# A change to a kernel

A Trainium2 kernel in Tile for eight cores. Each change is traced through the code before it is run; then its result is given, and at the end why.

## The inputs

From the reference program:

~~~python
kernel_name = 'mk_prb_d1_jaxref_r8_367c42'
_drawn_inputs = setup_float32
def setup_float32(seed: int=0):
    np.random.seed(seed)
    _w = jnp.asarray
    def _L0_attn_setup():
        import jax, jax.numpy as jnp
        import numpy as np
        EMBED_DIM = 128
        NUM_HEADS = 16
        D_K = EMBED_DIM // NUM_HEADS
        B, T = (4, 256)
        key = jax.random.key(0)
        k_x, k_wqkv, k_wo = jax.random.split(key, 3)
        x = jax.random.normal(k_x, (B, T, EMBED_DIM), dtype=jnp.float32)
        std = np.sqrt(2.0 / EMBED_DIM).astype(np.float32)
        W_qkv = jax.random.normal(k_wqkv, (EMBED_DIM, 3 * EMBED_DIM), dtype=jnp.float32) * std
        b_qkv = jnp.zeros((3 * EMBED_DIM,), dtype=jnp.float32)
        W_o = jax.random.normal(k_wo, (EMBED_DIM, EMBED_DIM), dtype=jnp.float32) * std
        b_o = jnp.zeros((EMBED_DIM,), dtype=jnp.float32)
        return {'x': x, 'W_qkv': W_qkv, 'b_qkv': b_qkv, 'W_o': W_o, 'b_o': b_o}
    _L0_attn_in = _L0_attn_setup()
    def _L0_ffn_setup():
        import jax, jax.numpy as jnp
        import numpy as np
        B, S, D, F, E, K = (2, 256, 128, 256, 8, 2)
        key = jax.random.key(0)
        ks = jax.random.split(key, 5)
        scale = 0.02
        return {'x': jax.random.normal(ks[0], (B, S, D), dtype=jnp.float32), 'Wg': jax.random.normal(ks[1], (E, D), dtype=jnp.float32) * scale, 'W1': jax.random.normal(ks[2], (E, F, D), dtype=jnp.float32) * scale, 'W2': jax.random.normal(ks[3], (E, F, D), dtype=jnp.float32) * scale, 'W3': jax.random.normal(ks[4], (E, D, F), dtype=jnp.float32) * scale}
    _L0_ffn_in = _L0_ffn_setup()
    _d = {'L0_attn_x': _L0_attn_in['x'], 'L0_attn_W_qkv': _L0_attn_in['W_qkv'], 'L0_attn_b_qkv': _L0_attn_in['b_qkv'], 'L0_attn_W_o': _L0_attn_in['W_o'], 'L0_attn_b_o': _L0_attn_in['b_o'], 'L0_ffn_Wg': _L0_ffn_in['Wg'], 'L0_ffn_W1': _L0_ffn_in['W1'], 'L0_ffn_W2': _L0_ffn_in['W2'], 'L0_ffn_W3': _L0_ffn_in['W3']}
    _x0 = _d['L0_attn_x']
    _d['L0_attn_x'] = jax.random.normal(jax.random.fold_in(jax.random.key(0), 1), (4, 512, 128), dtype=_x0.dtype)
    del _x0
    return _d
def setup_float32(seed=0):
    import zlib
    import numpy as np
    out = dict(_drawn_inputs(seed))
    spreads = {'L0_attn_b_qkv': (0.0, 0.1), 'L0_attn_b_o': (0.0, 0.345)}
    factors = {'L0_ffn_Wg': 8.0, 'L0_ffn_W1': 8.0, 'L0_ffn_W2': 8.0, 'L0_ffn_W3': 8.0}
    for name, (base, spread) in spreads.items():
        noise = np.random.default_rng([zlib.crc32(name.encode()), seed]).standard_normal(out[name].shape)
        drawn = base * np.exp(spread * noise) if base else spread * noise
        out[name] = jnp.asarray(drawn.astype(out[name].dtype))
    for name, factor in factors.items():
        out[name] = (out[name] * factor).astype(out[name].dtype)
    return out
def setup_inputs():
    return {k: jnp.asarray(v).astype(jnp.bfloat16) for k, v in setup_float32(0).items()}
~~~

## The kernel

This version passes the check below. Lines that stand in the diff are not repeated here, as marked.

~~~python
import ml_dtypes
import numpy as np
import concourse.bass as bass
from concourse import mybir
from concourse.kernels.custom_comms.operand import get_peer_info
from concourse.libnrt import ArmIdentity, TRN2_NUM_CORES_PER_NODE
BF = mybir.dt.bfloat16
F32 = mybir.dt.float32
I32 = mybir.dt.int32
ACT = mybir.ActivationFunctionType
ALU = mybir.AluOpType
AX = mybir.AxisListType
ENG = mybir.EngineType
T, D, H, DK, E, F = 512, 128, 16, 8, 8, 256
NEG = -1.0e30
SCALE = float(DK) ** -0.5
SUM_LO, SUM_HI = 1.0e-18, 1.0e18
N_ARMS = 4 * TRN2_NUM_CORES_PER_NODE
def input_shard_spec():
    every = ("core_a", "core_b", "hbm")
    return {
        "L0_attn_x": (("core_a", "core_b"), None, None),
        "L0_ffn_W1": (every, None, None),
        "L0_ffn_W2": (every, None, None),
        "L0_ffn_W3": (every, None, None),
    }
def _chip(arm):
    first = int(arm) // 8 * 8
    cores = [ArmIdentity(k, n=N_ARMS) for k in range(first, first + 8)]
    return [c.pa for c in sorted(cores, key=lambda c: c.logical % 8)]
# ... lines 31 to 52 stand in the diff
    x = ins["L0_attn_x"]
    wqkv, bqkv = ins["L0_attn_W_qkv"], ins["L0_attn_b_qkv"]
    wo, bo = ins["L0_attn_W_o"], ins["L0_attn_b_o"]
    wg, w1, w2, w3 = ins["L0_ffn_Wg"], ins["L0_ffn_W1"], ins["L0_ffn_W2"], ins["L0_ffn_W3"]
    out = outs[0]
    cb_np, hmx_np, tri_np = _constants()
    cb_d = nc.inline_tensor(cb_np.astype(ml_dtypes.bfloat16), name="const_cb")
    hmx_d = nc.inline_tensor(hmx_np.astype(ml_dtypes.bfloat16), name="const_hm")
    tri_d = nc.inline_tensor(tri_np.astype(ml_dtypes.bfloat16), name="const_tri")
    with (
        tc.sbuf_pool(name="sb", bufs=1) as sb,
        tc.psum_pool(name="ps", bufs=2) as ps,
        tc.psum_pool(name="ms", bufs=3) as ms,
        tc.psum_pool(name="ps1", bufs=1) as ps1,
        nc.allow_low_precision(reason="bf16 operands"),
# ... lines 68 to 99 stand in the diff
        nc.vector.memset(eps[:], 1e-5)
        ones = sb.tile([128, 128], BF, name="ones")
# ... lines 102 to 119 stand in the diff
            bank[:], lhsT=zero[:, 0:128], rhs=zero[:], start=True, stop=False, skip_group_check=True,
        )
        def after(ins, first):
            tc.add_manual_dep(
                ins.ins, first.ins.name,
                mybir.DependencyInfo(mybir.DependencyClass.NoSync, mybir.DependencyReason.DATA),
                reason="psum group order",
            )
# ... lines 128 to 211 stand in the diff
            for h in range(H):
                accumulate(
                    av[:, a, h, :], av0, P[:, j, h, 2 * a : 2 * a + 2, :].rearrange("p t i -> p (t i)"),
                    vaug[:, j, h, :],
                )
        rs = sb.tile([128, 2, H], F32, name="rs")
        at = sb.tile([128, 2, H, DK], BF, name="at")
        good = sb.tile([128, 2, H], BF, name="good")
        def normalize():
            nc.vector.reciprocal(rs[:], av[:, :, :, DK])
            nc.vector.tensor_tensor(
                at[:], av[:, :, :, 0:DK], rs[:].unsqueeze(3).to_broadcast([128, 2, H, DK]), op=ALU.mult
            )
        atT = sb.tile([128, 2, 128], BF, name="atT")
        xr = sb.tile([128, 2, D], F32, name="xr")
# ... lines 227 to 233 stand in the diff
            for a in range(2):
# ... lines 235 to 246 stand in the diff
        dm = sb.tile([128, 2], F32, name="dm")
# ... lines 248 to 279 stand in the diff
            nc.scalar.activation(e2[:], dm[:], ACT.Exp)
        def weight_steps():
            nc.vector.tensor_scalar(pr[:, :, 0], e2[:], 1.0, None, op0=ALU.add)
            nc.vector.tensor_tensor(
                pick[:], iota.unsqueeze(1).unsqueeze(1).to_broadcast([128, 2, 2, 8]),
                i8f[:].unsqueeze(3).to_broadcast([128, 2, 2, 8]), op=ALU.is_equal,
            )
            yield
            nc.vector.reciprocal(pr[:, :, 0], pr[:, :, 0])
            yield
            nc.vector.tensor_tensor(pr[:, :, 1], pr[:, :, 0], e2[:], op=ALU.mult)
            yield
            nc.vector.tensor_tensor(pick[:], pick[:], pr[:].unsqueeze(3).to_broadcast([128, 2, 2, 8]), op=ALU.mult)
            yield
            nc.vector.tensor_tensor(gate[:], pick[:, :, 0, :], pick[:, :, 1, :], op=ALU.add)
        xe = sb.tile([128, E, 2, 128], BF, name="xe")
        def gate_x(half):
            gb = ms.tile([128, 4, 2, 128], BF, name="gb", tag="ms")
# ... lines 298 to 304 stand in the diff
            )
        wt = sb.tile([128, 6, 128], BF, name="wt")
        wall = sb.tile([128, E, 6, 128], BF, name="wall")
# ... lines 308 to 410 stand in the diff
                for s in range(2):
                    nc.tensor.matmul(
                        h1[:, n, s, :], lhsT=wall[:, 4 * quad + n, s, :], rhs=xoT[:, a, :], start=True, stop=True
                    )
            return h1
        def silu(h1, lo, hi):
            sl = sb.tile([128, hi - lo, 2, 128], BF, name="sl", bufs=6)
            nc.scalar.activation(sl[:], h1[:, lo:hi], ACT.Silu)
            return sl
        def second(a, pair):
            h2 = ms.tile([128, 2, 2, 128], F32, name="h2", tag="ms")
            for n in range(2):
                for s in range(2):
                    e = 2 * pair + n
                    nc.tensor.matmul(
                        h2[:, n, s, :], lhsT=wall[:, e, 2 + s, :], rhs=xe[:, e, a, :], start=True, stop=True
                    )
            return h2
        def hidden(sl, h2):
            hid = sb.tile([128, 2, 2, 128], BF, name="hid", bufs=8)
            nc.vector.tensor_tensor(hid[:], sl, h2[:], op=ALU.mult)
            return hid
# ... lines 433 to 496 stand in the diff
        third(1, 3, hid[1, 3])
        order.__exit__(None, None, None)
        count = nc.values_load(
# ... lines 500 to 505 stand in the diff
                    qs[:].unsqueeze(1), QE[:, bass.ds(hh, 1), :, :].rearrange("p h t i -> p h (t i)")
                )
                for g in range(2):
                    rows = slice(64 * g, 64 * g + 64)
                    for a in range(2):
                        n = 2 * a + 2
                        sf = ps.tile([128, 2, 256], F32, name="sf", tag="sc")
                        nc.tensor.matmul(
                            sf[:, 0 : a + 1].rearrange("q a k -> q (a k)"),
                            lhsT=qs[rows, 128 * a : 128 * a + 128],
                            rhs=KT[g][rows, 0 : 256 * (a + 1)], start=True, stop=True,
                        )
                        sm = sb.tile([128, 2, 256], F32, name="sm", tag="sm")
                        if a:
                            nc.vector.tensor_copy(sm[:, 0, :], sf[:, 0, :])
                        nc.vector.tensor_tensor(
                            sm[:, a, :].unsqueeze(1), sf[:, a, :].unsqueeze(1),
                            tri[:, bass.ds(par, 1), :], op=ALU.add,
                        )
                        mx = sb.tile([128, 1], F32, name="mx", tag="mx")
# ... lines 526 to 540 stand in the diff
                        for j in range(n):
                            nc.tensor.matmul(
                                avf[:], lhsT=pts[:, j, :],
                                rhs=vaug[:, j, bass.ds(hh + 8 * g, 1), :].rearrange("p h d -> p (h d)"),
                                start=j == 0, stop=j == n - 1,
                            )
                        rf = sb.tile([128, 1], F32, name="rf", tag="rf")
                        nc.vector.reciprocal(rf[:], avf[:, DK : DK + 1])
                        nc.vector.tensor_scalar(
                            at[:, a, bass.ds(hh + 8 * g, 1), :].rearrange("p h d -> p (h d)"), avf[:, 0:DK], rf[:],
                            None, op0=ALU.mult,
                        )
# ... lines 553 to 559 stand in the diff
            (arrived,) = cc.sems
            for arm in tc.SwitchCoreId([ENG.Pool], n=N_ARMS):
                rank = arm.logical % 8
                cores = _chip(arm)
                if rank:
                    peer = get_peer_info(arm.pa, cores[0])
                    for a in range(2):
                        cc.remote_dma(
                            recv[:, rank // 2, a, rank % 2, :], o[:, a, :], remote_sem=arrived,
                            pid=peer.peer_pid, routing_id=peer.peer_routing_id,
                            dma_engine_mask=peer.peer_dma_mask,
                        )
                else:
                    cc.wait_entry_barrier(synchronizes=[recv[:]])
                    cc.wait_inc(arrived, 2 * sum(_engines(c, arm.pa) for c in cores[1:]), acquire=[recv[:]])
        ov = out.rearrange("b (a q p) d -> q b a p d", a=2, p=2)
        nc.sync.dma_start(out=ov[:, 0, :, 0, :], in_=o[:])
        nc.scalar.dma_start(out=ov[:, 0, :, 1, :], in_=recv[:, 0, :, 1, :])
        nc.sync.dma_start(
            out=ov[:, 1:4].rearrange("q b a p d -> q (b a) (p d)"),
            in_=recv[:, 1:4].rearrange("q b a p d -> q (b a) (p d)"),
        )
~~~

## The check

Each version is built for the chip and then run in the instruction-level simulator with its race detector on. The run must end, and the outputs must be finite and agree with the reference within bounds. A version can fail by a data race, a semaphore race, a deadlock, NaN or inf, wrong values, a read of memory that it has not written, or a refusal by the build. The simulator fills memory that was never written with NaN and refuses most reads of bytes that still belong to an earlier tile. Tile gives a tile its slot at its first write; tiles of one tag take their slots in the order in which the code first writes them, while other ready work may be reordered; a deadlock over slots is found when the kernel is built.

## Change 1, to the kernel above

~~~diff
--- before.py
+++ after.py
@@ -31,22 +31,17 @@
 def _engines(src, dst):
     return get_peer_info(src, dst).peer_dma_mask.bit_count()
 def _constants():
-    ident = np.eye(128, dtype=np.float32)
     iota = np.tile(np.arange(8, dtype=np.float32), (128, 1))
     hmx = np.zeros((128, 8, 64), np.float32)
     hmx[np.arange(128), (np.arange(128) // DK) % 8, :] = 1.0
-    c = np.arange(2)[:, None, None, None]
-    k = np.arange(64)[None, :, None, None]
-    p = np.arange(2)[None, None, :, None]
-    i = np.arange(64)[None, None, None, :]
-    keep = (2 * k + c <= 2 * i + p).astype(np.float32).reshape(128, 128)
-    q = np.arange(128)[:, None, None, None, None]
-    p = np.arange(2)[None, :, None, None, None]
-    f = np.arange(2)[None, None, :, None, None]
-    c = np.arange(2)[None, None, None, :, None]
-    k = np.arange(64)[None, None, None, None, :]
-    tri = np.where(128 * f + 2 * k + c > 2 * q + p, NEG, 0.0).astype(np.float32).reshape(128, 2, 256)
-    cb = np.concatenate([ident, keep, iota], axis=1)
+    k = np.arange(128)[:, None, None]
+    p = np.arange(2)[None, :, None]
+    i = np.arange(64)[None, None, :]
+    keep = (k <= 2 * i + p).astype(np.float32).reshape(128, 128)
+    q = np.arange(128)[:, None, None]
+    k = np.arange(256)[None, None, :]
+    tri = np.where(k > 2 * q + p, NEG, 0.0).astype(np.float32)
+    cb = np.concatenate([keep, iota], axis=1)
     return cb, hmx, tri
 def kernel(tc, ins, outs):
     nc = tc.nc
@@ -68,32 +63,39 @@
     ):
         order = tc.manual_schedule(engines={ENG.PE, ENG.DVE, ENG.Activation, ENG.Pool})
         order.__enter__()
-        x_sb = sb.tile([128, 2, 2, D], BF, name="x_sb")
-        for a in range(2):
-            nc.sync.dma_start(out=x_sb[:, a], in_=x[0, 256 * a : 256 * a + 256].rearrange("(q c) d -> q c d", c=2))
-        cbt = sb.tile([128, 264], BF, name="cbt")
-        nc.sync.dma_start(out=cbt[:], in_=cb_d[:, :])
-        ident, iota = cbt[:, 0:128], cbt[:, 256:264]
-        keep2 = cbt[:, 128:256].rearrange("k (p i) -> k p i", p=2)
+        x_sb = sb.tile([128, 4, D], BF, name="x_sb")
         wqkv_sb = sb.tile([128, 384], BF, name="wqkv_sb")
+        hmx = sb.tile([128, 8, 64], BF, name="hmx")
+        cbt = sb.tile([128, 136], BF, name="cbt")
+        xq = sb.tile([128, 2, 2, D], BF, name="xq")
+        wn = sb.tile([128, 3, 2, D], BF, name="wn")
+        wo_sb = sb.tile([128, D], BF, name="wo_sb")
+        bo_sb = sb.tile([1, D], BF, name="bo_sb")
+        tri = sb.tile([128, 2, 256], BF, name="tri")
+        nc.sync.dma_start(out=x_sb[:, 0:2], in_=x[0, 0:256].rearrange("(j p) d -> p j d", p=128))
         nc.scalar.dma_start(out=wqkv_sb[:], in_=wqkv[:, :])
-        bqv = sb.tile([128, 2], BF, name="bqv")
-        nc.gpsimd.dma_start(out=bqv[:], in_=bqkv.rearrange("(s p) -> p s", s=3)[:, 0::2])
-        hmx = sb.tile([128, 8, 64], BF, name="hmx")
-        wg_sb = sb.tile([8, D], BF, name="wg_sb")
-        nc.gpsimd.dma_start(out=wg_sb[:], in_=wg[:, :])
-        wn = sb.tile([128, 3, 2, D], BF, name="wn")
-        bo_sb = sb.tile([1, D], BF, name="bo_sb")
-        wo_sb = sb.tile([128, D], BF, name="wo_sb")
-        tri = sb.tile([128, 2, 256], BF, name="tri")
+        nc.scalar.preload_act_table_set("natural_log_exp_and_others")
+        nc.sync.dma_start(out=x_sb[:, 2:4], in_=x[0, 256:512].rearrange("(j p) d -> p j d", p=128))
+        nc.sync.dma_start(out=hmx[:], in_=hmx_d[:, :, :])
         nc.sync.dma_start(out=wn[:, 0], in_=w1[0].rearrange("(p s) d -> p s d", s=2))
         nc.sync.dma_start(out=wn[:, 1], in_=w2[0].rearrange("(p s) d -> p s d", s=2))
         nc.sync.dma_start(out=wn[:, 2].rearrange("d s f -> d (s f)"), in_=w3[0])
-        nc.sync.dma_start(out=hmx[:], in_=hmx_d[:, :, :])
+        nc.sync.dma_start(out=cbt[:], in_=cb_d[:, :])
+        nc.sync.dma_start(
+            out=xq[:].rearrange("q a c d -> q a (c d)"), in_=x[0].rearrange("(a q c) d -> q a (c d)", a=2, c=2)
+        )
         nc.sync.dma_start(out=wo_sb[:], in_=wo[:, :])
         nc.sync.dma_start(out=bo_sb[:], in_=bo[:].rearrange("(o d) -> o d", o=1))
         nc.sync.dma_start(out=tri[:], in_=tri_d[:, :, :])
-        nc.scalar.preload_act_table_set("natural_log_exp_and_others")
+        iota = cbt[:, 128:136]
+        keep2 = cbt[:, 0:128].rearrange("k (p i) -> k p i", p=2)
+        ident = sb.tile([128, 128], BF, name="ident")
+        center = sb.tile([128, 128], BF, name="center")
+        nc.vector.memset(ident[:], 0.0)
+        nc.gpsimd.affine_select(
+            out=ident[:], in_=ident[:], compare_op=ALU.not_equal, fill=1.0, base=0, pattern=[[-1, 128]],
+            channel_multiplier=1,
+        )
         zero = sb.tile([128, 512], BF, name="zero")
         nc.vector.memset(zero[:], 0.0)
         eps = sb.tile([128, 1], F32, name="eps")
@@ -102,18 +104,23 @@
         nc.vector.memset(ones[:], 1.0)
         pid = nc.vector.partition_id()
         par = nc.vector.snap(pid % 2, min_val=0, max_val=1)
+        bqv = sb.tile([128, 2], BF, name="bqv")
+        nc.gpsimd.dma_start(out=bqv[:], in_=bqkv.rearrange("(s p) -> p s", s=3)[:, 0::2])
+        wg_sb = sb.tile([8, D], BF, name="wg_sb")
+        nc.gpsimd.dma_start(out=wg_sb[:], in_=wg[:, :])
         P = sb.tile([128, 4, H, 4, 64], BF, name="P")
         vaug = sb.tile([128, 4, H, DK + 1], BF, name="vaug")
         recv = sb.tile([128, 4, 2, 2, D], BF, name="recv")
         bq = sb.tile([128, 1], F32, name="bq")
         bv = sb.tile([128, 128], BF, name="bv")
         KT = [sb.tile([128, 512], BF, name=f"KT{g}") for g in range(2)]
+        for g in range(2):
+            nc.vector.memset(KT[g][64 - 64 * g : 128 - 64 * g, :], 0.0)
+        nc.vector.tensor_scalar(center[:], ident[:], -1.0 / D, None, op0=ALU.add)
         nc.gpsimd.memset(vaug[:, :, :, DK : DK + 1], 1.0)
-        for g in range(2):
-            nc.gpsimd.memset(KT[g][64 - 64 * g : 128 - 64 * g, :], 0.0)
         nc.gpsimd.memset(P[:, 1, :, 0, :], 0.0)
+        nc.gpsimd.memset(P[:, 3, :, 2, :], 0.0)
         nc.gpsimd.tensor_copy(bq[:], bqv[:, 0:1])
-        nc.gpsimd.memset(recv[:], 0.0)
         bank = ps1.tile([128, 512], F32, name="bank")
         av = bank[:, 0:288].rearrange("p (a h d) -> p a h d", a=2, h=H)
         av0 = nc.tensor.matmul(
@@ -128,84 +135,88 @@
         def accumulate(dst, first, lhsT, rhs):
             m = nc.tensor.matmul(dst, lhsT=lhsT, rhs=rhs, start=False, stop=False, skip_group_check=True)
             after(m, first)
-        def spin(n):
+        def spin(n, w=224):
             for _ in range(n):
-                accumulate(bank[:, 288:512], av0, zero[:, 0:128], zero[:, 0:224])
-        spin(12)
+                accumulate(bank[:, 288 : 288 + w], av0, zero[:, 0:128], zero[:, 0:w])
+        spin(6)
         st = sb.tile([128, 4, 6], F32, name="st")
-        mv = sb.tile([128, 2, 2, 2], F32, name="mv")
-        lnv = sb.tile([128, 2, 2], F32, name="lnv")
-        rstd = sb.tile([128, 2, 2], F32, name="rstd")
-        xn = sb.tile([128, 2, 2, D], BF, name="xn")
-        for a in range(2):
-            for c in range(2):
-                nc.vector.bn_stats(st[:, 2 * a + c, :], x_sb[:, a, c, :])
-            for c in range(2):
-                nc.vector.bn_aggr(mv[:, a, c, :], st[:, 2 * a + c, :])
-            nc.scalar.activation(lnv[:, a, :], mv[:, a, :, 1], ACT.Ln, bias=eps[:])
-            nc.scalar.activation(rstd[:, a, :], lnv[:, a, :], ACT.Exp, scale=-0.5)
-        def apply_norm(a, c):
-            nc.vector.tensor_scalar(
-                xn[:, a, c, :], x_sb[:, a, c, :], mv[:, a, c, 0:1], rstd[:, a, c : c + 1],
-                op0=ALU.subtract, op1=ALU.mult,
-            )
-        xT = sb.tile([128, 4, 128], BF, name="xT")
+        mv = sb.tile([128, 4, 2], F32, name="mv")
+        lnv = sb.tile([128, 4], F32, name="lnv")
+        rstd = sb.tile([128, 4], F32, name="rstd")
+        rsb = sb.tile([128, 4], BF, name="rsb")
+        def stats(a):
+            two = slice(2 * a, 2 * a + 2)
+            for j in (2 * a, 2 * a + 1):
+                nc.vector.bn_stats(st[:, j, :], x_sb[:, j, :])
+            for j in (2 * a, 2 * a + 1):
+                nc.vector.bn_aggr(mv[:, j, :], st[:, j, :])
+        def inverse_std(a):
+            two = slice(2 * a, 2 * a + 2)
+            nc.scalar.activation(lnv[:, two], mv[:, two, 1], ACT.Ln, bias=eps[:])
+            for dst in (rsb, rstd):
+                nc.scalar.activation(dst[:, two], lnv[:, two], ACT.Exp, scale=-0.5)
+        rT = sb.tile([128, 4, 128], BF, name="rT")
+        xro = sb.tile([128, 2, 128], BF, name="xro")
+        rso = sb.tile([128, 2, 128], BF, name="rso")
         xoT = sb.tile([128, 2, 128], BF, name="xoT")
-        tps = [ms.tile([128, 2, 128], BF, name=f"tp{a}", tag="ms") for a in range(2)]
+        wc = sb.tile([128, 384], BF, name="wc")
+        rtp = [ms.tile([128, 2, 128], BF, name="rtp0", tag="ms"), None]
+        wcp = ms.tile([128, 384], F32, name="wcp", tag="ms")
+        rbp = [ms.tile([128, 2, 128], BF, name="rbp0", tag="ms"), None]
         qps = [ms.tile([128, 128], F32, name="q0", tag="ms"), None]
-        kps = [ms.tile([128, 256], F32, name=f"k{a}", tag="ms") for a in range(2)]
-        vps = ms.tile([128, 4, H, DK], F32, name="vps", tag="ms")
-        qps[1] = ms.tile([128, 128], F32, name="q1", tag="ms")
-        wps = ps.tile([128, 2, 8, 128], BF, name="wps", tag="sc")
-        rps = ps.tile([128, 520], BF, name="rps", tag="sc")
+        kps = [ps.tile([128, 256], F32, name="k0", tag="sc"), None]
+        rtp[1] = ps.tile([128, 2, 128], BF, name="rtp1", tag="sc")
         def flip_x(a):
-            for c in range(2):
-                nc.tensor.transpose(tps[a][:, c, :], xn[:, a, c, :], ident)
-        def keep_x(a, copy):
-            copy(
-                xT[:, 2 * a : 2 * a + 2, :].rearrange("p f (c i) -> p f c i", c=2),
-                tps[a][:].rearrange("p c (f i) -> p f c i", f=2),
-            )
+            for f in range(2):
+                nc.tensor.transpose(rtp[a][:, f, :], x_sb[:, 2 * a + f, :], ident[:])
+        def keep_x(a):
+            nc.scalar.copy(rT[:, 2 * a : 2 * a + 2, :], rtp[a][:])
+        def mine(src):
+            return src.rearrange("p f (i c) -> p f i c", c=2)[:, :, :, bass.ds(par, 1)]
         def own_x(a):
             nc.vector.tensor_copy(
-                xoT[:, a, :].rearrange("p (f i) -> p f i", f=2), xT[:, 2 * a : 2 * a + 2, bass.ds(par * 64, 64)]
-            )
+                xro[:, a, :].rearrange("p (f i) -> p f i", f=2).unsqueeze(3), mine(rT[:, 2 * a : 2 * a + 2, :])
+            )
+        def spread(a):
+            for f in range(2):
+                nc.tensor.transpose(
+                    rbp[a][:, f, :], rsb[:, 2 * a + f : 2 * a + f + 1].to_broadcast([128, 128]), ident[:]
+                )
+        def own_std(a):
+            nc.vector.tensor_copy(rso[:, a, :].rearrange("p (f i) -> p f i", f=2).unsqueeze(3), mine(rbp[a][:]))
         qT = sb.tile([128, 256], BF, name="qT")
         QE = sb.tile([128, 8, 4, 64], BF, name="QE")
         def mm_k(a):
             nc.tensor.matmul(
-                kps[a][:], lhsT=wqkv_sb[:, 128:256], rhs=xT[:, 2 * a : 2 * a + 2, :],
-                start=True, stop=True,
+                kps[a][:], lhsT=wc[:, 128:256], rhs=rT[:, 2 * a : 2 * a + 2, :], start=True, stop=True,
             )
         def mm_q(a):
-            nc.tensor.matmul(
-                qps[a][:], lhsT=wqkv_sb[:, 0:128], rhs=xoT[:, a, :], start=True, stop=True
-            )
-        def keep_k(a):
+            nc.tensor.matmul(qps[a][:], lhsT=wc[:, 0:128], rhs=xro[:, a, :], start=True, stop=True)
+        def keep_k(a, copy):
             for g in range(2):
                 rows = slice(64 * g, 64 * g + 64)
-                nc.scalar.copy(KT[g][rows, 256 * a : 256 * a + 256], kps[a][rows, :])
+                copy(KT[g][rows, 256 * a : 256 * a + 256], kps[a][rows, :])
         def keep_q(a):
-            nc.vector.tensor_scalar(
-                qT[:, 128 * a : 128 * a + 128], qps[a][:], bq[:], None, op0=ALU.add
-            )
+            q = qT[:, 128 * a : 128 * a + 128]
+            nc.vector.tensor_tensor(q, qps[a][:], rso[:, a, :], op=ALU.mult)
+            nc.vector.tensor_scalar(q, q, bq[:], SCALE, op0=ALU.add, op1=ALU.mult)
         def expand_q(t):
             nc.vector.tensor_tensor(
                 QE[:, :, t, :], qT[:, 64 * t : 64 * t + 64].unsqueeze(1).to_broadcast([128, 8, 64]), hmx[:],
                 op=ALU.mult,
             )
-        xo = sb.tile([128, 2, D], BF, name="xo")
         keep = sb.tile([128, 64], BF, name="keep")
-        own = sb.tile([128, 2, 2], F32, name="own")
         def scores(j, t):
             s = ps.tile([128, 2, 8, 64], F32, name="s", tag="sc")
             for g in range(2):
                 nc.tensor.matmul(
                     s[:, g, :, :], lhsT=KT[g][:, 128 * j : 128 * j + 128], rhs=QE[:, :, t, :], start=True, stop=True
                 )
-            nc.scalar.activation(P[:, j, :, t, :], s[:].rearrange("p g h i -> p (g h) i"), ACT.Exp, scale=SCALE)
-        def mask(j):
-            nc.vector.tensor_tensor(
+            nc.scalar.activation(
+                P[:, j, :, t, :], s[:].rearrange("p g h i -> p (g h) i"), ACT.Exp, scale=rstd[:, j : j + 1]
+            )
+        def mask(j, eng=nc.vector):
+            eng.tensor_tensor(
                 P[:, j, :, j, :], P[:, j, :, j, :], keep[:].unsqueeze(1).to_broadcast([128, H, 64]), op=ALU.mult
             )
         def attend(a, j):
@@ -227,7 +238,7 @@
         def turn():
             atp = ms.tile([128, 2, 128], BF, name="atp", tag="ms")
             for a in range(2):
-                nc.tensor.transpose(atp[:, a, :], at[:, a, :, :].rearrange("p h d -> p (h d)"), ident)
+                nc.tensor.transpose(atp[:, a, :], at[:, a, :, :].rearrange("p h d -> p (h d)"), ident[:])
             nc.vector.tensor_copy(atT[:], atp[:])
         def project():
             yo = ms.tile([128, 2, D], F32, name="yo", tag="ms")
@@ -235,12 +246,13 @@
                 nc.tensor.matmul(yo[:, a, :], lhsT=ones[0:1, :], rhs=bo_sb[:], start=True, stop=False)
                 nc.tensor.matmul(yo[:, a, :], lhsT=bv[:], rhs=wo_sb[:], start=False, stop=False)
                 nc.tensor.matmul(yo[:, a, :], lhsT=atT[:, a, :], rhs=wo_sb[:], start=False, stop=True)
-            nc.vector.tensor_tensor(xr[:], yo[:], xo[:], op=ALU.add)
-        rT = sb.tile([128, 520], BF, name="rT")
-        wgT = rT[:, 512:520]
+            nc.vector.tensor_tensor(
+                xr[:].unsqueeze(2), yo[:].unsqueeze(2), xq[:, :, bass.ds(par, 1), :], op=ALU.add
+            )
+        wgT = sb.tile([128, 8], BF, name="wgT")
+        wgc = sb.tile([128, 2, 8], BF, name="wgc")
         gate = sb.tile([128, 2, 8], BF, name="gate")
-        gsb = sb.tile([128, 3, 8], F32, name="gsb")
-        sc = sb.tile([128, 2, 8], F32, name="sc")
+        rsn = sb.tile([128, 2], F32, name="rsn")
         m8 = sb.tile([128, 2, 8], F32, name="m8")
         i8 = sb.tile([128, 2, 8], mybir.dt.uint32, name="i8")
         i8f = sb.tile([128, 2, 2], F32, name="i8f")
@@ -248,32 +260,31 @@
         e2 = sb.tile([128, 2], F32, name="e2")
         pr = sb.tile([128, 2, 2], F32, name="pr")
         pick = sb.tile([128, 2, 2, 8], F32, name="pick")
+        def gating_weights(eng):
+            wgp = ms.tile([128, 8], BF, name="wgp", tag="ms")
+            nc.tensor.transpose(wgp[:], wg_sb[:], ident[0:8, 0:8])
+            eng.tensor_copy(wgT[:], wgp[:])
+            wgf = ms.tile([128, 8], F32, name="wgf", tag="ms")
+            nc.tensor.matmul(wgf[:], lhsT=center[:], rhs=wgT[:], start=True, stop=True)
+            eng.tensor_copy(wgc[:, 0, :], wgf[:])
+            eng.tensor_tensor(wgc[:, 1, :], wgf[:], wgc[:, 0, :], op=ALU.subtract)
         def gating_scores():
-            gps = ms.tile([128, 3, 2, 8], F32, name="gps", tag="ms")
+            gps = ms.tile([128, 3, 8], F32, name="gps", tag="ms")
             for a in range(2):
-                for c in range(2):
-                    nc.tensor.matmul(gps[:, a, c, :], lhsT=rT[:, 256 * a + 128 * c : 256 * a + 128 * c + 128], rhs=wgT, start=True, stop=True)
-            nc.tensor.matmul(gps[:, 2, 0, :], lhsT=ones[:], rhs=wgT, start=True, stop=True)
+                for k in range(2):
+                    nc.tensor.matmul(gps[:, a, :], lhsT=xro[:, a, :], rhs=wgc[:, k, :], start=k == 0, stop=k == 1)
+                nc.tensor.matmul(gps[:, 2, a : a + 1], lhsT=rso[0:1, a, :], rhs=ones[0:1, 0:1], start=True, stop=True)
             return gps
         def gating_steps(gps):
-            nc.vector.tensor_copy(gsb[:, 0:2, :].unsqueeze(2), gps[:, 0:2, bass.ds(par, 1), :])
-            nc.vector.tensor_copy(gsb[:, 2, :], gps[:, 2, 0, :])
-            yield
-            nc.vector.tensor_tensor(
-                sc[:], gsb[:, 2, :].unsqueeze(1).to_broadcast([128, 2, 8]),
-                own[:, :, 0].unsqueeze(2).to_broadcast([128, 2, 8]), op=ALU.mult,
-            )
-            yield
-            nc.vector.tensor_tensor(sc[:], gsb[:, 0:2, :], sc[:], op=ALU.subtract)
-            yield
             for a in range(2):
-                nc.vector.max(m8[:, a, :], sc[:, a, :])
+                nc.vector.max(m8[:, a, :], gps[:, a, :])
+            nc.vector.tensor_copy(rsn[:], gps[:, 2, 0:2])
             yield
             nc.vector.tensor_tensor(dm[:], m8[:, :, 1], m8[:, :, 0], op=ALU.subtract)
             for a in range(2):
-                nc.vector.max_index(i8[:, a, :], m8[:, a, :], sc[:, a, :])
+                nc.vector.max_index(i8[:, a, :], m8[:, a, :], gps[:, a, :])
             yield
-            nc.vector.tensor_tensor(dm[:], dm[:], own[:, :, 1], op=ALU.mult)
+            nc.vector.tensor_tensor(dm[:], dm[:], rsn[:], op=ALU.mult)
             nc.vector.tensor_copy(i8f[:], i8[:, :, 0:2])
             yield
         def gating_exp():
@@ -298,7 +309,7 @@
             for n in range(4):
                 for a in range(2):
                     e = 4 * half + n
-                    nc.tensor.transpose(gb[:, n, a, :], gate[:, a, e : e + 1].to_broadcast([128, 128]), ident)
+                    nc.tensor.transpose(gb[:, n, a, :], gate[:, a, e : e + 1].to_broadcast([128, 128]), ident[:])
             nc.vector.tensor_tensor(
                 xe[:, 4 * half : 4 * half + 4, :, :], gb[:], xoT[:].unsqueeze(1).to_broadcast([128, 4, 2, 128]),
                 op=ALU.mult,
@@ -308,103 +319,110 @@
         def flip_w(m):
             for s in range(2):
                 blk = wn[:, m].rearrange("d s f -> d (s f)")[:, s::2] if m == 2 else wn[:, m, s, :]
-                nc.tensor.transpose(wps[:, m // 2, 2 * (m % 2) + s, :], blk, ident)
-        def flip_raw(a):
-            for c in range(2):
-                n = 256 * a + 128 * c
-                nc.tensor.transpose(rps[:, n : n + 128], x_sb[:, a, c, :], ident)
-        flip_raw(0)
-        flip_w(0)
-        flip_w(1)
-        apply_norm(0, 0)
-        apply_norm(0, 1)
+                nc.tensor.transpose(wps[:, 2 * m + s, :], blk, ident[:])
+        stats(0)
         flip_x(0)
-        apply_norm(1, 0)
-        apply_norm(1, 1)
-        nc.scalar.copy(wt[:, 0:4], wps[:, 0, 0:4])
-        flip_w(2)
-        keep_x(0, nc.vector.tensor_copy)
+        spin(1)
+        nc.tensor.matmul(wcp[:, 0:256], lhsT=center[:], rhs=wqkv_sb[:, 0:256], start=True, stop=True)
+        nc.tensor.matmul(wcp[:, 256:384], lhsT=center[:], rhs=wqkv_sb[:, 256:384], start=True, stop=True)
+        keep_x(0)
+        inverse_std(0)
+        nc.scalar.copy(wc[:], wcp[:])
+        spread(0)
+        own_x(0)
+        own_std(0)
         flip_x(1)
-        nc.scalar.copy(wt[:, 4:6], wps[:, 1, 0:2])
-        nc.vector.tensor_copy(keep[:].unsqueeze(1), keep2[:, bass.ds(par, 1), :])
-        own_x(0)
+        mm_q(0)
         mm_k(0)
-        mm_q(0)
-        keep_k(0)
-        keep_x(1, nc.vector.tensor_copy)
-        flip_raw(1)
-        nc.tensor.transpose(rps[:, 512:520], wg_sb[:], ident[0:8, 0:8])
+        keep_k(0, nc.scalar.copy)
+        keep_q(0)
+        expand_q(0)
+        expand_q(1)
+        keep_x(1)
+        wps = ms.tile([128, 6, 128], BF, name="wps", tag="ms")
+        for m in range(3):
+            flip_w(m)
+        scores(0, 0)
+        kps[1] = ms.tile([128, 256], F32, name="k1", tag="ms")
         mm_k(1)
-        keep_k(1)
-        keep_q(0)
-        nc.vector.tensor_copy(own[:, :, 0].unsqueeze(2), mv[:, :, bass.ds(par, 1), 0])
-        expand_q(0)
+        scores(1, 1)
+        stats(1)
+        inverse_std(1)
+        nc.vector.tensor_copy(wt[:], wps[:])
+        keep_k(1, nc.vector.tensor_copy)
         with tc.collective(replica_groups=[list(range(8))], shared_outs=[wall[:]], sems=1) as cc:
             (landed,) = cc.sems
             for arm in tc.SwitchCoreId([ENG.Pool], n=N_ARMS):
                 rank = arm.logical % 8
                 cores = _chip(arm)
-                for k in range(8):
-                    dst = (rank + k) % 8
-                    peer = get_peer_info(arm.pa, cores[dst])
-                    cc.remote_dma(
-                        wall[:, rank], wt[:], remote_sem=landed, pid=peer.peer_pid,
-                        routing_id=peer.peer_routing_id, dma_engine_mask=peer.peer_dma_mask,
-                    )
-                cc.wait_inc(landed, sum(_engines(c, arm.pa) for c in cores), acquire=[wall[:]])
-        nc.gpsimd.memset(P[:, 3, :, 2, :], 0.0)
+                masks = [get_peer_info(arm.pa, c).peer_dma_mask for c in cores]
+                near = min(masks)
+                moves = []
+                for same in sorted(set(masks)):
+                    to = [c for c, m in zip(cores, masks) if m == same]
+                    moves.append((same if same == near else same & ~near, to))
+                cc.remote_dma_fused([
+                    bass.RemoteDMATransfer(
+                        dma_engine_mask=engines, srcs=[wt[:]],
+                        dsts=[
+                            bass.Dst(
+                                wall[:, rank], rid=get_peer_info(arm.pa, c).peer_routing_id,
+                                pnc=get_peer_info(arm.pa, c).peer_pid, write_sem=landed.sem,
+                            ) for c in to
+                        ],
+                    ) for engines, to in moves
+                ])
+                total = sum(e.bit_count() * len(to) for e, to in moves)
+                cc.wait_inc(landed, total, acquire=[wall[:]])
         nc.gpsimd.tensor_copy(bv[:], bqv[:, 1:2].to_broadcast([128, 128]))
-        def mm_v(j):
-            nc.tensor.matmul(vps[:, j, :, :], lhsT=xT[:, j, :], rhs=wqkv_sb[:, 256:384], start=True, stop=True)
+        nc.gpsimd.memset(recv[:], 0.0)
+        rbp[1] = ms.tile([128, 2, 128], BF, name="rbp1", tag="ms")
+        spread(1)
+        own_x(1)
+        own_std(1)
+        qps[1] = ms.tile([128, 128], F32, name="q1", tag="ms")
+        mm_q(1)
+        keep_q(1)
+        expand_q(2)
+        vps = ms.tile([128, 4, H, DK], F32, name="vps", tag="ms")
         for j in range(4):
-            mm_v(j)
-        spin(1)
-        scores(0, 0)
-        expand_q(1)
-        own_x(1)
-        mm_q(1)
-        scores(1, 1)
-        nc.vector.tensor_copy(rT[:], rps[:])
+            nc.tensor.matmul(vps[:, j, :, :], lhsT=rT[:, j, :], rhs=wc[:, 256:384], start=True, stop=True)
+        scores(0, 1)
+        gating_weights(nc.vector)
         gps = gating_scores()
-        keep_q(1)
-        nc.vector.tensor_copy(own[:, :, 1].unsqueeze(2), rstd[:, :, bass.ds(par, 1)])
-        expand_q(2)
+        scores(2, 2)
+        expand_q(3)
         steps = gating_steps(gps)
         next(steps)
-        scores(0, 1)
-        spin(2)
-        expand_q(3)
+        nc.vector.tensor_tensor(
+            vaug[:, :, :, 0:DK], vps[:], rstd[:].unsqueeze(2).unsqueeze(3).to_broadcast([128, 4, H, DK]), op=ALU.mult
+        )
         next(steps)
-        nc.vector.tensor_copy(vaug[:, :, :, 0:DK], vps[:])
+        nc.vector.tensor_copy(keep[:].unsqueeze(1), keep2[:, bass.ds(par, 1), :])
         next(steps)
-        scores(2, 2)
-        spin(2)
-        nc.vector.tensor_copy(xo[:].unsqueeze(2), x_sb[:, :, bass.ds(par, 1), :])
-        next(steps)
+        xc = ms.tile([128, 256], F32, name="xc", tag="ms")
+        nc.tensor.matmul(xc[:], lhsT=center[:], rhs=xro[:].rearrange("p a i -> p (a i)"), start=True, stop=True)
+        nc.vector.tensor_tensor(
+            xoT[:].rearrange("p a i -> p (a i)"), xc[:], rso[:].rearrange("p a i -> p (a i)"), op=ALU.mult
+        )
+        gating_exp()
+        scores(3, 3)
         mask(0)
-        next(steps)
-        next(steps)
-        scores(3, 3)
-        gating_exp()
+        scores(0, 2)
+        for _ in weight_steps():
+            pass
         mask(1)
         attend(0, 0)
-        scores(0, 2)
-        attend(0, 1)
-        steps = weight_steps()
-        mask(2)
-        next(steps)
-        next(steps)
-        scores(0, 3)
-        next(steps)
-        mask(3)
-        for _ in steps:
-            pass
-        spin(2)
         scores(1, 2)
         gate_x(0)
+        attend(0, 1)
+        scores(0, 3)
+        gate_x(1)
         scores(1, 3)
-        gate_x(1)
-        attend(1, 3)
+        mask(2)
+        mask(3)
+        scores(2, 3)
+        nc.scalar.preload_act_table_set("silu_and_others")
         def first(a, quad):
             h1 = ps.tile([128, 4, 2, 128], F32, name="h1", tag="sc")
             for n in range(4):
@@ -433,64 +451,69 @@
         def third(a, pair, hid):
             for n in range(2):
                 for s in range(2):
-                    accumulate(acc[:, a, :], acc0, hid[:, n, s, :], wall[:, 2 * pair + n, 4 + s, :])
+                    accumulate(accs[a], starts[a], hid[:, n, s, :], wall[:, 2 * pair + n, 4 + s, :])
         kept = {}
         def keep_second(a, pair):
             h2 = second(a, pair)
             kept[a, pair] = sb.tile([128, 2, 2, 128], BF, name=f"h2_{a}{pair}")
             nc.vector.tensor_copy(kept[a, pair][:], h2[:])
+        sl, hid, h2, h1 = {}, {}, {}, {}
         keep_second(0, 0)
-        scores(2, 3)
-        nc.scalar.preload_act_table_set("silu_and_others")
         attend(1, 0)
         keep_second(0, 1)
+        attend(1, 3)
+        h1[0, 0] = first(0, 0)
+        keep_second(0, 2)
+        sl[0, 0] = silu(h1[0, 0], 0, 4)
+        h1[0, 1] = first(0, 1)
+        sl[0, 1] = silu(h1[0, 1], 0, 4)
         attend(1, 1)
-        keep_second(0, 2)
-        h00 = first(0, 0)
         attend(1, 2)
-        h01 = first(0, 1)
-        keep_second(0, 3)
         normalize()
         nc.vector.tensor_scalar(good[:], av[:, :, :, DK], SUM_LO, None, op0=ALU.is_ge)
+        nc.vector.scalar_tensor_tensor(good[:], av[:, :, :, DK], SUM_HI, good[:], op0=ALU.is_le, op1=ALU.mult)
         cnt = sb.tile([1, 1], I32, name="cnt")
         cntf = sb.tile([1, 1], F32, name="cntf")
-        sl, hid = {}, {}
-        sl[0, 0] = silu(h00, 0, 4)
+        keep_second(0, 3)
+        keep_second(1, 0)
         turn()
-        nc.vector.scalar_tensor_tensor(good[:], av[:, :, :, DK], SUM_HI, good[:], op0=ALU.is_le, op1=ALU.mult)
+        h1[1, 0] = first(1, 0)
+        sl[1, 0] = silu(h1[1, 0], 0, 4)
         cps = ms.tile([1, 32], F32, name="cps", tag="ms")
         nc.tensor.matmul(cps[:], lhsT=ones[:, 0:1], rhs=good[:].rearrange("p a h -> p (a h)"), start=True, stop=True)
+        accs = [bank[:, 0:128], None]
+        starts = [
+            nc.tensor.matmul(
+                accs[0], lhsT=zero[:, 0:128], rhs=zero[:, 0:128], start=True, stop=False, skip_group_check=True
+            ),
+            None,
+        ]
         hid[0, 0] = hidden(sl[0, 0][:, 0:2], kept[0, 0])
         hid[0, 1] = hidden(sl[0, 0][:, 2:4], kept[0, 1])
-        h10 = first(1, 0)
-        sl[0, 1] = silu(h01, 0, 4)
         nc.vector.tensor_reduce(cntf[:], cps[:], axis=AX.X, op=ALU.add)
-        acc = ms.tile([128, 2, D], F32, name="acc", tag="ms")
-        acc0 = nc.tensor.matmul(
-            acc[:].rearrange("p a d -> p (a d)"), lhsT=zero[:, 0:128], rhs=zero[:, 0:256],
-            start=True, stop=False, skip_group_check=True,
-        )
-        keep_second(1, 0)
+        third(0, 0, hid[0, 0])
+        third(0, 1, hid[0, 1])
+        keep_second(1, 1)
+        h1[1, 1] = first(1, 1)
         nc.vector.tensor_copy(cnt[:], cntf[:])
-        third(0, 0, hid[0, 0])
-        h11 = first(1, 1)
-        third(0, 1, hid[0, 1])
         hid[0, 2] = hidden(sl[0, 1][:, 0:2], kept[0, 2])
         hid[0, 3] = hidden(sl[0, 1][:, 2:4], kept[0, 3])
-        sl[1, 0] = silu(h10, 0, 4)
+        sla = silu(h1[1, 1], 0, 2)
+        slb = silu(h1[1, 1], 2, 4)
         project()
-        h2 = {}
-        h2[1, 1] = second(1, 1)
         third(0, 2, hid[0, 2])
         third(0, 3, hid[0, 3])
+        acc1 = ms.tile([128, D], F32, name="acc", tag="ms")
+        accs[1] = acc1[:]
+        starts[1] = nc.tensor.matmul(
+            accs[1], lhsT=zero[:, 0:128], rhs=zero[:, 0:128], start=True, stop=False, skip_group_check=True
+        )
         h2[1, 2] = second(1, 2)
+        h2[1, 3] = second(1, 3)
         hid[1, 0] = hidden(sl[1, 0][:, 0:2], kept[1, 0])
-        hid[1, 1] = hidden(sl[1, 0][:, 2:4], h2[1, 1])
+        hid[1, 1] = hidden(sl[1, 0][:, 2:4], kept[1, 1])
         third(1, 0, hid[1, 0])
-        h2[1, 3] = second(1, 3)
         third(1, 1, hid[1, 1])
-        sla = silu(h11, 0, 2)
-        slb = silu(h11, 2, 4)
         hid[1, 2] = hidden(sla[:], h2[1, 2])
         third(1, 2, hid[1, 2])
         hid[1, 3] = hidden(slb[:], h2[1, 3])
@@ -500,6 +523,11 @@
             cnt[0:1, 0:1], min_val=0, max_val=4096,
         )
         with tc.If(count < 2 * H * 128):
+            rba = ps.tile([128, 4, 128], BF, name="rba", tag="sc")
+            for j in range(4):
+                nc.tensor.transpose(rba[:, j, :], rsb[:, j : j + 1].to_broadcast([128, 128]), ident[:])
+            for g in range(2):
+                nc.vector.tensor_tensor(KT[g][:], KT[g][:], rba[:].rearrange("p j k -> p (j k)"), op=ALU.mult)
             with tc.For_i(0, 8, 1) as hh:
                 qs = sb.tile([128, 256], BF, name="qs")
                 nc.vector.tensor_copy(
@@ -526,15 +554,15 @@
                         nc.vector.tensor_reduce(
                             mx[:], sm[:, 0 : a + 1, :].rearrange("q a k -> q (a k)"), axis=AX.X, op=ALU.max
                         )
-                        nc.vector.tensor_scalar(mx[:], mx[:], -SCALE, None, op0=ALU.mult)
+                        nc.vector.tensor_scalar(mx[:], mx[:], -1.0, None, op0=ALU.mult)
                         pf = sb.tile([128, 512], BF, name="pf", tag="pf")
                         nc.scalar.activation(
                             pf[:, 0 : 256 * (a + 1)],
-                            sm[:, 0 : a + 1, :].rearrange("q a k -> q (a k)"), ACT.Exp, scale=SCALE, bias=mx[:],
+                            sm[:, 0 : a + 1, :].rearrange("q a k -> q (a k)"), ACT.Exp, bias=mx[:],
                         )
                         pt = ps.tile([128, 4, 128], BF, name="pt", tag="sc")
                         for j in range(n):
-                            nc.tensor.transpose(pt[:, j, :], pf[:, 128 * j : 128 * j + 128], ident)
+                            nc.tensor.transpose(pt[:, j, :], pf[:, 128 * j : 128 * j + 128], ident[:])
                         pts = sb.tile([128, 4, 128], BF, name="pts", tag="pts")
                         nc.vector.tensor_copy(pts[:, 0:n, :], pt[:, 0:n, :])
                         avf = ps.tile([128, DK + 1], F32, name="avf", tag="sc")
@@ -553,7 +581,8 @@
             turn()
             project()
         o = sb.tile([128, 2, D], BF, name="o")
-        nc.vector.tensor_tensor(o[:], acc[:], xr[:], op=ALU.add)
+        for a in range(2):
+            nc.vector.tensor_tensor(o[:, a, :], accs[a], xr[:, a, :], op=ALU.add)
         with tc.collective(
             replica_groups=[list(range(8))], shared_outs=[recv[:]], sems=1
         ) as cc:
~~~

### Trace

1. Hunks in order.
- `_constants`: token order becomes natural; `cb` shrinks to 136 columns (`keep`, `iota`).
- Loads: `x_sb` is [128,4,D]; new `xq`; `ident` and `center` are built on chip.
- `KT` memsets move to DVE; the `P[:, 3, :, 2, :]` memset moves up and the `recv` memset moves down on Pool.
- Norm: `apply_norm` goes. `center` is folded into `wc` and `wgc`, `rstd` into `qT`, the `Exp` scale and `vaug`.
- PSUM: `rtp`, `wcp`, `rbp`, `wps`, `wgp`, `wgf`, `xc` in tag `ms` (3 slots); `rtp1` and `k0` in `sc` (2 slots).
- First collective: `remote_dma_fused`, with a new total for `landed`.
- Accumulator: `accs[0]` is `bank[:, 0:128]`, over `av`; `accs[1]` is a new `ms` tile.
- Fallback: `KT` is scaled through `rba`; `SCALE` is removed there.

2. Constants and token order. `x_sb[p,j]` is token 128j+p. `mine` splits a 128-token block as `(i c)` and takes c=par, so own query (t,i) is token 128t+2i+par. `keep` is k <= 2i+p: for t=0, i=0, par=0 only k=0 survives; for i=63, par=1 all 128 do. `tri` broadcasts to (128,2,256) with k > 2q+p. `xq` row (a,q,c) is 256a+2q+c, and q=64f+i gives 256a+128f+2i+c, the order of `xro`. The three layouts agree.

3. Does the algebra still give the normed values? `center` is I−1/128; 127/128 and −1/128 are exact in bf16. `wc` = center·W, so `kps` holds (x−mean)W without rstd. Keys lie on partitions of `s`, and `scale=rstd[:, j : j + 1]` multiplies per key. `keep_q` computes (q·rso + bq)·SCALE. `vaug` is `vps` times `rstd` per token, and its ones column is not scaled. `xoT` is the centred own x times `rso`. A positive rstd does not alter top-2 order, and `dm` is multiplied by `rsn`, as `own[:, :, 1]` did. Splitting `wgc` into a bf16 value and its remainder keeps the gate scores accurate. No value is lost.

4. Who writes each new name before its read? `ident`: DVE memset, then Pool `affine_select` fills the diagonal where p−col is 0. `center` reads it afterwards on DVE, a tracked dependence. `rsb` and `rstd` columns 0:2 come from `inverse_std(0)`, 2:4 from `inverse_std(1)`. `spread(1)`, `scores(2, 2)` and `vaug` come after the latter. `gps[:, 2, 0:2]` is written by two K=1 matmuls, and `rsn` copies only those two columns. All six blocks of `wps` are flipped before the `wt` copy. `xro` is complete after `own_x(1)`, before `gating_scores` and `xc`.

5. Operand rules. `max` and `max_index` now read PSUM; `max_index` pairs SBUF `m8` with PSUM `gps`. `wgf` minus `wgc[:, 0, :]` has one PSUM input, and so do the `xr` and `KT`·`rba` operations. A bf16 PSUM read at an odd element, as `own_std` makes for par=1, is legal by the Trainium skill's PSUM page, which asks only element alignment. Pool touches no PSUM. `par` is a DVE register and all its users are on DVE.

6. Which `P` blocks does `attend` read? Written: j=0 with t=0..3; (1,1),(1,2),(1,3); (2,2),(2,3); (3,3). The zeros at (1,0) and (3,2) come from Pool, both before the collective. `attend(0, ·)` reads t=0,1 for j=0,1; `attend(1, ·)` reads t=2,3 for j=0..3. The set is covered, and every diagonal `mask(j)` is written before its `attend`.

7. PSUM space: `sc` has 2 slots of 4096 bytes (`h1`), 4 banks; `ms` has 3 banks, largest tiles 2048 bytes (`vps`, `gb`, `h2`); `bank` is 1. That is 8 of 8.

8. Slots at the start. First writes in `ms`: rtp0, wcp, rbp0, q0, wps, k1, rbp1, q1, vps, wgp, wgf, gps, xc. q0 needs `keep_x(0)` on ACT, wps the `wc` copy, k1 `own_std(0)`, rbp1 `keep_q(0)`, q1 the `wt` copy, vps `keep_k(1)`: each is earlier in its engine's order and waits on no later PE instruction. In `sc`: rtp1, k0, then `s`. `scores(0, 0)` needs `keep_k(0)`, which precedes its exp on ACT; `scores(1, 1)` needs `keep_x(1)`, also earlier there.

9. Suspicion: does `gps` need the slot of `vps`? `vps` is released by the `vaug` operation, which stands on DVE behind the first `next(steps)`, a reader of `gps`. Under strict rotation that would be a cycle. The earlier kernel held `acc` to the end while keep_second(1,0), yo and h2[1,1] followed it; rotation would have put h2[1,1] on `acc`'s slot and locked. Tile draws from free slots. `wgp` is freed by the `wgT` copy, before `wgf` on PE, so `gps` has a slot while `vps` stays live. The cycle is absent.

10. Slots at the end. `acc1`, h2[1,2] and h2[1,3] fill three slots; `yo` must be free first. Its reader `xr` stands on DVE before hid[1,0] and depends on earlier PE work. In `sc`, h1[1,0] needs `silu` of h1[0,0] and h1[1,1] that of h1[0,1], both earlier on ACT. `sl` takes 5 of 6 and `hid` 8 of 8. Progress holds.

11. Reuse of `bank`. The `starts[0]` matmul has `start=True` on columns 0:128 after `normalize` and both `good` operations have read `av`; overlapping reads of one tile give tracked waits. The PSUM page says the first matmul clears bits over the whole bank and sets those it writes. Nothing in 128:512 accumulates later (no spin, no attend), and `third(0, ·)` adds onto zero. The fallback writes `at` from `avf`, not `av`. Sound.

12. `recv`: is rank 0's memset, now after the first collective, ordered before the peers' writes? Formerly it stood ahead of the first collective. The second collective names `shared_outs=[recv[:]]` and rank 0 calls `cc.wait_entry_barrier(synchronizes=[recv[:]])`; the memset precedes that collective on Pool, and a collective sends ready signals that peers wait for. Closed as far as the printed code shows.

13. `landed`. `near = min(masks)`; another mask is numerically larger, so it is no subset of `near`, and `same & ~near` is never empty. Each destination gets one increment per engine, in the unit of the earlier count. The wait uses the core's own outgoing sum; arrivals depend on the other cores' masks. The two match if the chip's masks are symmetric between cores. `get_peer_info`'s values are not printed, so that cannot be closed by counting. The fused call stays in the same collective, and `wall` has no earlier writer.

14. Fallback: `qs` already carries `SCALE`, `KT` gains rstd from `rba`, so the plain `Exp` and −1.0 bias are consistent. `rba` is released before the loop. Every use of the bare name `ident` is now `ident[:]`.

15. Weighing. No certain fault was found. The riskiest new accesses are the fused transfer with its outgoing total, the one open point (a hang if masks were lopsided), and the accumulator over `av`, closed by the DVE reads that precede `starts[0]`. The forecast is that the version passes.

Verdict before the run: it passes the check (chance of passing: 77 in 100).

### Result

The version passed the check.

## Why change 1 passed

A near version read memory that it had not written, or went out of bounds:

~~~text
concourse.bass_interp.WorkerFailure: Worker process crashed during simulation: 6 (exit code 1), 7 (exit code 1)
Worker 6 raised RuntimeError: Attempt to read data for sbuf tensor recv_150 (id: 24) accessed memory that's uninitialized
(The other workers' errors are in this exception's `raised`, and on stderr.)
~~~

From that version to this one:

~~~diff
--- before.py
+++ after.py
@@ -376,4 +376,5 @@
                 cc.wait_inc(landed, total, acquire=[wall[:]])
         nc.gpsimd.tensor_copy(bv[:], bqv[:, 1:2].to_broadcast([128, 128]))
+        nc.gpsimd.memset(recv[:], 0.0)
         rbp[1] = ms.tile([128, 2, 128], BF, name="rbp1", tag="ms")
         spread(1)
~~~

The weakest place is `recv` on the seven cores that receive nothing. In the last collective only rank 0 is a destination: the other arms take `if rank:` and write `recv[:, rank // 2, a, rank % 2, :]` at `cores[0]`, not at home. Yet the stores after the collective stand outside the arms, so every core runs `in_=recv[:, 0, :, 1, :]` and `in_=recv[:, 1:4]...`. On ranks 1 to 7 the only printed writer of those bytes is `nc.gpsimd.memset(recv[:], 0.0)`.

The change takes that line out of the block before the first collective and puts it back after the `bv` copy. The near version differs by that one line alone, and workers 6 and 7 crashed; worker 6 raised `Attempt to read data for sbuf tensor recv_150` on uninitialized memory, and worker 7's own error is not printed. The message names the tensor, not the reader; the only reads of `recv` in the printed code are the two final stores.

The rule comes from the checker: a DMA store may not read SBUF memory never written, even where the value matters to no one. On rank 0 the later memset must still precede the peers' writes; `shared_outs=[recv[:]]` of the last collective is the printed line for that, since its ready signal follows the memset and the peers wait for it, and the race detector raised nothing.

On a chip. No chip run of this version is shown, and a pass in the simulator leaves that open.

The trace in hindsight. The forecast rested on steps 8 to 13. Step 12 met the deciding line but asked only about order on rank 0 ("the memset precedes that collective on Pool"); it never asked who writes `recv` on the other seven cores, and step 4's list of first writers omits it. Step 13 left the outgoing total open ("cannot be closed by counting"), since `get_peer_info`'s values are not printed; the pass settles that the announced count was reached in this run, since every announced count is waited for by the end of the kernel. Step 9 rested on a builder habit inferred from the earlier kernel; the build's success settles that no slot cycle was found.

To carry over. When a memset is moved or dropped in a kernel where only one rank receives, check the other ranks' first read of that buffer as well as the receiver's ordering: here unconditional final stores read `recv` on all eight cores.
